# A change to a kernel

A Trainium2 kernel in raw Bass. Each change is traced through the code before it is run; then its result is given, and at the end why.

## The inputs

From the reference program:

~~~python
kernel_name = 'mk_macaron_d1_jaxref_r4_0318c1'
_drawn_inputs = setup_inputs
def setup_inputs(seed: int=0):
    np.random.seed(seed)
    _w = jnp.asarray
    def _L0_attn_setup():
        import jax, jax.numpy as jnp
        import numpy as np
        NUM_HEADS = 16
        ROPE_BASE = 10000.0
        QK_GAIN_INIT = 12.0
        EPS = 1e-06
        ROPE_MASK = jnp.asarray(np.tile([1.0, 0.0], NUM_HEADS // 2), dtype=jnp.float32)
        def _rope_cos_sin(seqlen, head_dim, dtype):
            half = head_dim // 2
            inv_freq = ROPE_BASE ** (-jnp.arange(0, half, dtype=jnp.float32) / half)
            theta = jnp.arange(seqlen, dtype=jnp.float32)[:, None] * inv_freq[None, :]
            return (jnp.cos(theta).astype(dtype), jnp.sin(theta).astype(dtype))
        def _apply_rope(t, cos, sin):
            d2 = t.shape[-1] // 2
            t1, t2 = (t[..., :d2], t[..., d2:])
            c = cos[None, :, None, :]
            s = sin[None, :, None, :]
            return jnp.concatenate([t1 * c - t2 * s, t1 * s + t2 * c], axis=-1)
        def _unit_norm(t):
            return t * jax.lax.rsqrt(jnp.sum(t * t, axis=-1, keepdims=True) + EPS)
        key = jax.random.key(seed)
        k0, k1, k2 = jax.random.split(key, 3)
        B, S, Dm = (2, 512, 512)
        x = jax.random.normal(k0, (B, S, Dm), dtype=jnp.float32)
        w_qkv = jax.random.normal(k1, (Dm, 3 * Dm), dtype=jnp.float32) * Dm ** (-0.5)
        w_out = jax.random.normal(k2, (Dm, Dm), dtype=jnp.float32) * Dm ** (-0.5)
        q_gain = jnp.full((NUM_HEADS,), QK_GAIN_INIT, dtype=jnp.float32)
        return {'x': x, 'w_qkv': w_qkv, 'w_out': w_out, 'q_gain': q_gain}
    _L0_attn_in = _L0_attn_setup()
    def _L0_ffn_setup():
        import jax, jax.numpy as jnp
        import numpy as np
        DIM_IN = 512
        DIM_HIDDEN = 2048
        key = jax.random.key(seed)
        k_x, k_g, k_u, k_d = jax.random.split(key, 4)
        s_in = 1.0 / np.sqrt(DIM_IN)
        s_hid = 1.0 / np.sqrt(DIM_HIDDEN)
        x = jax.random.normal(k_x, (4, 512, DIM_IN), dtype=jnp.float32)
        w_gate = jax.random.uniform(k_g, (DIM_HIDDEN, DIM_IN), jnp.float32, -s_in, s_in)
        w_up = jax.random.uniform(k_u, (DIM_HIDDEN, DIM_IN), jnp.float32, -s_in, s_in)
        w_down = jax.random.uniform(k_d, (DIM_IN, DIM_HIDDEN), jnp.float32, -s_hid, s_hid)
        return {'x': x, 'w_gate': w_gate, 'w_up': w_up, 'w_down': w_down}
    _L0_ffn_in = _L0_ffn_setup()
    _d = {'L0_attn_x': _L0_attn_in['x'], 'L0_attn_w_qkv': _L0_attn_in['w_qkv'], 'L0_attn_w_out': _L0_attn_in['w_out'], 'L0_attn_q_gain': _L0_attn_in['q_gain'], 'L0_ffn_w_gate': _L0_ffn_in['w_gate'], 'L0_ffn_w_up': _L0_ffn_in['w_up'], 'L0_ffn_w_down': _L0_ffn_in['w_down']}
    _x0 = _d['L0_attn_x']
    _d['L0_attn_x'] = jax.random.normal(jax.random.fold_in(jax.random.key(seed), 1), (8, 512, 512), dtype=_x0.dtype)
    del _x0
    return _d
def setup_inputs(seed=0):
    import zlib
    import numpy as np
    out = dict(_drawn_inputs(seed))
    spreads = {'L0_attn_q_gain': (12.0, 0.2)}
    factors = {}
    for name, (base, spread) in spreads.items():
        noise = np.random.default_rng([zlib.crc32(name.encode()), seed]).standard_normal(out[name].shape)
        drawn = base * np.exp(spread * noise) if base else spread * noise
        out[name] = jnp.asarray(drawn.astype(out[name].dtype))
    for name, factor in factors.items():
        out[name] = (out[name] * factor).astype(out[name].dtype)
    return out
~~~

## The kernel

This version passes the check below. Parts that the changes do not touch are left out, as marked.

~~~python
import concourse.bass as bass
from concourse import mybir
from concourse.alu_op_type import AluOpType as ALU
ACT = mybir.ActivationFunctionType
AX_X = mybir.AxisListType.X
RMAX = bass.bass_isa.ReduceOp.max
F32, F16, BF16, I32 = mybir.dt.float32, mybir.dt.float16, mybir.dt.bfloat16, mybir.dt.int32
P = 128
B, S, D, H = 8, 512, 512, 16
HD = D // H
HID = 2048
KC = D // P
TT = S // P
HC = HID // P
HH = H // 2
TH = S // 2
GH = 4
ST = 3 * HD
MR = 2 * GH
# ... lines 20 to 23 left out
LEAST = 2.0 ** -60
MASKED = -1e36
EXP_BITS = 0x7F800000
LN2 = 0.6931471805599453
def build(nc, x, w_qkv, w_out, q_gain, w_gate, w_up, w_down, rope, out):
    def sb(name, cols, dt):
        return nc.alloc_sbuf_tensor(name, [P, cols], dt)
    WG = sb("WG", 2 * KC * HID, F16)[:, :].rearrange("p (s k n) -> p s k n", s=2, k=KC)
    WU = sb("WU", 2 * KC * HID, F16)[:, :].rearrange("p (s k n) -> p s k n", s=2, k=KC)
    WD = sb("WD", 2 * HC * D, F16)[:, :].rearrange("p (s k n) -> p s k n", s=2, k=HC)
# ... lines 34 to 36 left out
    for name, words in (("xa", TT * D), ("xt", KC * S), ("ffn", 2 * TH + 2 * TH), ("xn", D), ("qt", HH * S // 2),
# ... lines 38 to 49 left out
    xa = words("xa").rearrange("p (t d) -> p t d", t=TT)
    xb = words("xb").rearrange("p (t d) -> p t d", t=TT)
    X = [xa, xb]
# ... lines 53 to 67 left out
    ropeU = words("work", 4 * D, D // 2)
    ropeV = words("work", 4 * D + D // 2, D // 2)
    STK = halves("work", 5 * D, HH * ST).rearrange("p (h c) -> p h c", h=2 * HH)
    fH = [words("ffn", TH * i, TH) for i in range(2)]
    HP = [[halves("ffn", 2 * TH + TH * q + TH // 2 * i, TH // 2) for q in range(2)] for i in range(2)]
    FAR = HC - 2
    far = arena[:, place["qt"][0] + D:place["qt"][0] + D + FAR * TH].bitcast(F16).rearrange("p (j s n) -> p j s n", j=FAR, s=2)
    def H2(j):
# ... lines 76 to 81 stand in the diff
    WDflat = WD.rearrange("p s k n -> p (s k n)").bitcast(F32)
    RAWD = [WDflat[:, HID * i:HID * (i + 1)] for i in range(4)]
    RAWO = words("xb")
    ident = sb("ident", P, F32)
    ident16 = sb("ident16", P, F16)
    identb = sb("identb", P, BF16)
    maskq = sb("maskq", P, BF16)
    ropet = sb("ropet", TT * 64, F32)
    ropev = ropet[:, :].rearrange("p (t c) -> p t c", t=TT)
    gain = sb("gain", 5 * H, F32)
# ... lines 92 to 98 stand in the diff
    qmax = sb("qmax", KC, F32)
    pick = sb("pick", GH, F32)
    dmax = sb("dmax", HC, F32)
    pgs = sb("pgs", HC, F32)
    gmax = sb("gmax", 3, F32)
    gall = sb("gall", 3, F32)
    gpow = sb("gpow", 3, F32)
    grec = sb("grec", 3, F32)
# ... lines 107 to 121 left out
    def ps(b, a=0, n=512):
        return psum[:, b * 512 + a:b * 512 + a + n]
    def ps16(b):
        return psum[:, b * 512:(b + 1) * 512].bitcast(F16)
    def wd_bank(m):
        return (0, 1, 2, 6, 7)[m % 5]
    QSEG = {3: 0, 2: 512, 0: 896, 1: 1024}
    KSEG = {0: 0, 1: 512, 3: 896, 2: 1024}
# ... lines 130 to 136 stand in the diff
        st_hi st_lo qt_ps kt_ps qt_ev kt_ev s1_ps smax_done mst_done mt_ps mt_copied mrow_done
        s2_ps exp_done cut_done phi_done plo_done pv_ps y_read ynorm_done yt_ps yt_hi yt_lo op_ps
        gu_ps tanh_done a_done gated h_hi h_lo down_done dve_chain pool_chain"""
    s = {n: nc.alloc_semaphore(n) for n in names.split()}
    STEPS = 2 * HC
    PARK = nc.dram_tensor("park", (2, TH, D), F32, kind="Internal").ap()
    EARLY, LATER = (2, 0, 1), (B - 3, 1, 0)
    HALVES = [(0, 0, 0), (0, 0, 1), EARLY, (1, 0, 0), (1, 0, 1), (0, 1, 0), (0, 1, 1), (2, 0, 0)]
# ... lines 145 to 147 left out
    steps = [(b, f, HC * th + c) for b, f, th in HALVES for c in range(HC)]
# ... lines 149 to 152 left out
        p, th = slot(b, u, t // 2)
        return X[p][:, 2 * th + t % 2, :]
    def xt_of(b, u, t):
        p, th = slot(b, u, t // 2)
        return XT[p][:, :, :, th * TH + t % 2 * P:th * TH + (t % 2 + 1) * P]
    def ffn_units(j):
# ... lines 159 to 162 left out
        units = [gate, up, down] if i % HC == 0 else [down, gate, up]
        if HC < j <= n:
            units[0] = units[0] + [("gated", j - 1)]
            units[1] = units[1] + [("parts", j - 1)]
        if down and i % HC == HC - 1:
# ... lines 168 to 171 left out
    def order():
        o = []
        pieces = []
        for j in range(HC):
            pieces += [[("gate", j)] + [("gated", j - 1)] * (j > 0), [("up", j)] + [("parts", j - 1)] * (j > 0)]
        pieces += [[("down", 0), ("gated", HC - 1)], [("down", 1), ("parts", HC - 1)]] + [[("down", j)] for j in range(2, HC - 2)]
        pieces += [piece for j in range(HC, len(steps) + 2) for piece in ffn_units(j)]
# ... lines 179 to 185 left out
        def put(*stages):
            if goal["count"] is not None:
                return
            for stage in stages:
                seen[stage] = at[0]
                o.append(stage)
                held[0] = stage[0] == "values" or held[0] and stage[0] != "y out"
        def normalize(after, b, u, tiles):
            stage = {}
            for i, t in enumerate(tiles):
                for n, name in zip(PACE, ("stats", "norm", "turn", "split")):
                    stage.setdefault(3 * i + n, []).append((name, b, u, t))
            for n in range(max(stage) + 1):
                side.append((after, sorted(stage.get(n, []), key=lambda x: ("split", "turn", "norm", "stats").index(x[0]))))
        def next_side():
            _, stages = side.pop(0)
            put(*stages)
            turned[:] = [stage for stage in stages if stage[0] == "turn"]
        def beside():
            if side and at[0] >= side[0][0] and not (held[0] and "turn" in [name for name, *_ in side[0][1]]):
                next_side()
        def piece(light=True):
            if at[0] == len(pieces) or goal["count"] is not None:
                return
            for name, j in [stage for stage in pieces[at[0]] if stage[0] == "gate"]:
                b, f, i = steps[j]
                while i % HC == 0 and ("split", b, 2 * f, 2 * (i // HC) + 1) not in seen:
                    next_side()
            put(*pieces[at[0]])
            at[0] += 1
            if later and at[0] >= later[0][0]:
                put(later.pop(0)[1])
            for name, j in [stage for stage in pieces[at[0] - 1] if stage[0] == "residual"]:
                b, f, i = steps[j]
                th = i // HC
                tiles = (2 * th, 2 * th + 1)
                if (b, f, th) == EARLY:
                    put(("store", "x1", b, th))
                    later.append((at[0] + 3, ("load", "x", 1, 1)))
# ... lines 225 to 227 left out
                else:
                    put(("store", "out", b, th))
                    after = {(0, 1): (2, 1, 1), (B - 2, 0): (B - 3, 2, 0)}.get((b, th), (b + 2, 0, th))
                    if after[0] < B and (b, f, th) != LATER:
                        later.append((at[0] + 3, ("load", ("x", "x1", "x2")[after[1]], after[0], after[2])))
# ... lines 233 to 244 left out
        def bank3(*stages):
            while turned and goal["count"] is None:
                piece()
            put(*stages)
# ... lines 249 to 251 left out
        def projections(b, hf, w):
            for t in range(TT + 1):
                if t < TT:
                    until(("split", b, 1, t))
                    put(("qkv", b, hf, t))
                if t:
                    put(("unit", b, hf, t - 1))
                if t < TT:
                    put(("qk out", b, hf, t))
                fill(w["qk"] if t else w["qk first"])
                if t == 0 and hf:
                    bank3(("y turn", b, 0, 1))
                if t < TT:
                    put(("v out", b, hf, t))
                if t == TT:
                    fill(w["ends"])
                if t:
                    put(("stack", b, hf, t - 1))
                    fill(w["stack"])
                    bank3(("stack turn", b, hf, t - 1), ("stack out", b, hf, t - 1))
# ... lines 272 to 274 left out
        def maxima(b, hf, h, w):
            put(("scores max", b, hf, h))
            for bank in range(3):
                fill(w, False)
                put(("row max", b, hf, h, bank))
        def max_group(b, hf, g, w):
            put(("maxima", b, hf, g))
            fill(w["maxima"])
            bank3(("max rows", b, hf, g))
            fill(w["max rows"])
            put(("max rows copy", b, hf, g))
        def heads(b, hf, w):
# ... lines 287 to 289 left out
            for h in range(HH):
                put(("scores", b, hf, h), ("exp", b, hf, h, 0))
                fill(w["scores"])
                put(("exp", b, hf, h, 1))
                if h:
                    bank3(("values", b, hf, h - 1))
                fill(w["exp"])
                put(("exp high", b, hf, h, 0))
                if h:
                    put(("y out", b, hf, h - 1))
                fill(w["high"])
                put(("exp high", b, hf, h, 1))
                if h:
                    put(("y norm", b, hf, h - 1))
                put(("exp low", b, hf, h, 0))
                fill(w["low"], False)
                put(("exp low", b, hf, h, 1))
                if h == GH:
                    bank3(("y turn", b, hf, 0))
# ... lines 309 to 314 left out
            if hf == 0:
                bank3(("values", b, hf, HH - 1))
                fill(w["end values"])
                put(("y out", b, hf, HH - 1), ("y norm", b, hf, HH - 1))
        def out(b, w):
            put(("out part", b, 0))
            bank3(("values", b, 1, HH - 1))
            fill(w["out 0"])
            put(("y out", b, 1, HH - 1), ("y norm", b, 1, HH - 1), ("out part", b, 1))
            fill(w["out 1"])
            bank3(("y turn", b, 1, 1))
            put(("out part", b, 2))
            fill(w["out 2"])
            for t in range(TT - 1):
                put(("out", b, t), ("out residual", b, t))
# ... lines 330 to 332 left out
            put(("out part", b, TT - 1), ("out", b, TT - 1), ("out residual", b, TT - 1))
            if b == B - 3:
                put(("store", "x2", b, 0))
                if goal["count"] is None:
                    later.append((at[0] + 3, ("load", "x", B - 1, 0)))
        def attention(b):
            w = FEW if b in SHORT else MANY
            for hf in range(2):
# ... lines 341 to 359 stand in the diff
        late.update({37 + 2 * k: [("magnitude", 0, k)] for k in range(KC)})
        late.update({45: [("magnitude", 1, 0)], 47: [("scales", 0, 0)], 50: [("weights", 1, 0)]})
        late.update({53 + 2 * g: [("pickers", g)] for g in range(GH)})
        late.update({52 + 4 * k: [("weights", 0, k)] for k in range(KC)})
        while ("split", 0, 1, 1) not in seen or at[0] < first_piece[2, 0, HC] - 12:
            piece()
            put(*late.get(at[0], []))
# ... lines 367 to 369 left out
        for b in range(B):
# ... lines 371 to 375 left out
            end = first_piece[b, 1, 0 if b != B - 3 else HC] - 3 * LEFT
# ... lines 377 to 388 left out
    MANY = {"qk": 1.88, "qk first": 1, "ends": 3, "stack": 2, "v first": 1.25, "turned": 1, "max first": 0.4,
            "maxima": 1, "max rows": 1, "scores": 1, "exp": 1.5, "high": 1, "low": 1, "max": 1,
            "head": 1, "end": 1, "end values": 1, "out 0": 1, "out 1": 2, "out 2": 1, "out 3": 1}
    FEW = {"qk": 1, "qk first": 2, "ends": 2.4, "stack": 2, "v first": 1, "turned": 1, "max first": 0.32,
           "maxima": 1, "max rows": 1, "scores": 0.8, "exp": 1.2, "high": 0.8, "low": 0.8, "max": 0.56,
           "head": 0.56, "end": 1, "end values": 1, "out 0": 1.25, "out 1": 1.25, "out 2": 1, "out 3": 1.5}
    ORDER = order()
    norms = [stage[1:] for stage in ORDER if stage[0] == "norm"]
    place_of_norm = {norm: k for k, norm in enumerate(norms)}
# ... lines 398 to 401 left out
    def head_no(b, hf, h):
        return b * H + hf * HH + h
# ... lines 404 to 412 left out
    def loaded(what):
        th = 0 if what in LOADS[0] else 1
        return f"x_in{th}", 16 * (LOADS[th].index(what) + 1)
    def stored(what):
        th = 0 if what in STORES[0] else 1
        return f"stored{th}", 16 * (STORES[th].index(what) + 1)
    def run(stages):
        for stage in ORDER:
            if stage[0] in stages:
                stages[stage[0]](*stage[1:])
    with nc.Block() as block:
        @block.sync
# ... lines 425 to 440 stand in the diff
            sp.wait_ge(s["w_tr"], 8)
            sp.dma_start(RAWO.rearrange("p (k n) -> p k n", k=KC), w_out.rearrange("(k p) n -> p k n", p=P)).then_inc(s["out_in"], 16)
            sp.wait_ge(s["pro_lo"], 1)
            sp.wait_ge(s["xn_done"], TT)
            sp.dma_start(xb[:, 0:2, :], half_of(x[1], 0)).then_inc(s["x_in0"], 16)
            sp.dma_start(xb[:, 2:4, :], half_of(x[2], 1)).then_inc(s["x_in1"], 16)
            def store(kind, b, th):
                what = kind, b, th
                if kind == "out":
                    name, k = half_done(b, 1, th)
                    sp.wait_ge(s[name], k)
                    (p, at), to = slot(b, 2, th), half_of(out[b], th)
                elif kind == "x1":
                    name, k = half_done(b, 0, th)
                    sp.wait_ge(s[name], k)
                    (p, at), to = slot(b, 0, th), PARK[0].rearrange("(t p) d -> p t d", p=P)
                else:
                    sp.wait_ge(s["x2_done"], TT * b + 2 * th + 2)
                    (p, at), to = (b % 2, th), PARK[1].rearrange("(t p) d -> p t d", p=P)
                sp.dma_start(to, X[p][:, 2 * at:2 * at + 2, :]).then_inc(s[stored(what)[0]], 16)
            def load(kind, b, th):
                what = kind, b, th
                if kind == "x1":
                    name, k = stored(what)
                    sp.wait_ge(s[name], k)
                    gone, at, of = ("out", 0, 1), (b % 2, th), PARK[0].rearrange("(t p) d -> p t d", p=P)
                elif kind == "x2":
                    name, k = stored(what)
                    sp.wait_ge(s[name], k)
                    gone, at, of = ("out", B - 2, 0), slot(b, 2, th), PARK[1].rearrange("(t p) d -> p t d", p=P)
                else:
                    gone = {(1, 1): ("x1", 2, 1), (B - 1, 0): ("x2", B - 3, 0)}.get((b, th), ("out", b - 2, th))
                    at, of = slot(b, 0, th), half_of(x[b], th)
                name, k = stored(gone)
                sp.wait_ge(s[name], k)
                p, half = at
                sp.dma_start(X[p][:, 2 * half:2 * half + 2, :], of).then_inc(s[loaded(what)[0]], 16)
            run({"store": store, "load": load})
            for th in range(2):
                sp.wait_ge(s[f"stored{th}"], 16 * len(STORES[th]))
        @block.gpsimd
        def _(pool):
            n = [0]
            def link(ins):
                n[0] += 1
                ins.then_inc(s["pool_pro"], 1)
                pool.wait_ge(s["pool_pro"], n[0])
            for m in (ident, ident16, identb, maskq):
                link(nc.gpsimd.memset(m[:, :], 0.0))
            link(nc.gpsimd.memset(mhalf[:, :], -0.5))
            rows = pick[ST:ST + MR, :]
            link(nc.gpsimd.memset(rows, 4096.0))
            link(nc.gpsimd.affine_select(out=rows, in_=rows, compare_op=ALU.is_ge, fill=0.0, base=0, pattern=[[-2, GH]], channel_multiplier=1))
            link(nc.gpsimd.affine_select(out=rows, in_=rows, compare_op=ALU.is_ge, fill=0.0, base=1, pattern=[[2, GH]], channel_multiplier=-1))
            link(nc.gpsimd.memset(mst[:, :], 0.0))
            link(nc.gpsimd.memset(halves("v"), 1.0))
            for m in (ident, ident16, identb):
                link(nc.gpsimd.affine_select(out=m[:, :], in_=m[:, :], compare_op=ALU.not_equal, fill=1.0,
                                             base=0, pattern=[[-1, P]], channel_multiplier=1))
            nc.gpsimd.affine_select(out=maskq[:, :], in_=maskq[:, :], compare_op=ALU.is_ge, fill=MASKED,
                                    base=0, pattern=[[-1, P]], channel_multiplier=1).then_inc(s["c_made"], 1)
# ... lines 502 to 507 stand in the diff
            def qkv_out(b, hf, t):
                c = slice(16 * (t % 2), 16 * (t % 2) + 16)
                pool.wait_ge(s["ssq_ready"], tile_no(b, hf, t) + 1)
                nc.gpsimd.tensor_tensor(rn[:, c], ss2[:, c], mhalf[:, :], ALU.pow).then_inc(s["r_ready"], 1)
            def rotate(b, hf, t):
                pool.wait_ge(s["qn_done"], tile_no(b, hf, t) + 1)
                ev = qn[t % 2].rearrange("p (e o c) -> p e o c", o=2, c=HD)[:, :, 0, :]
# ... lines 515 to 517 left out
                def table(a, w):
                    return ropev[:, t, a:a + w].unsqueeze(1).broadcast_to([P, HH, w])
                nc.gpsimd.tensor_tensor(U, ev, table(0, HD), ALU.mult)
                nc.gpsimd.tensor_tensor(W[:, :, 0:hw], ev[:, :, hw:HD], table(HD, hw), ALU.mult)
                turns[0] += 1
                nc.gpsimd.tensor_tensor(W[:, :, hw:HD], ev[:, :, 0:hw], table(HD + hw, hw), ALU.mult).then_inc(s["pool_chain"], 1)
                pool.wait_ge(s["pool_chain"], turns[0])
                nc.gpsimd.tensor_tensor(ev, U, W, ALU.add).then_inc(s["rope_done"], 1)
            def exp(b, hf, h, m):
# ... lines 527 to 531 left out
                if m:
                    zero(P32[:, KSEG[1]:KSEG[1] + P].unsqueeze(1), 1)
                    zero(P32[:, KSEG[3]:KSEG[3] + 2 * P].rearrange("p (a n) -> p a n", a=2), 2).then_inc(s["cut_done"], 1)
                else:
                    zero(P32[:, 0:P].unsqueeze(1), 1).then_inc(s["cut_done"], 1)
            def wd_scales(*_):
                pool.wait_ge(s["gmax_in"], 1)
                nc.gpsimd.partition_all_reduce(gall[:, 0:1], gmax[:, 0:1], P, RMAX).then_inc(s["gmax_all"], 1)
# ... lines 540 to 551 stand in the diff
            def w_out(j):
                act.wait_ge(s["w_tr"], j + 1)
                W = WG if j < 4 else WU
                for k in range(KC):
                    nc.scalar.activation(W[:, 0, k, (j % 4) * 512:(j % 4 + 1) * 512], ps((j % 2) * 4 + k), ACT.Copy).then_inc(s["w_hi"], 1)
            def wait(name, k):
                act.wait_ge(s[name], k)
            def wd_out(m):
# ... lines 560 to 562 left out
            def wd_parts(k):
                act.wait_ge(s["scales"], 1)
# ... lines 565 to 570 left out
            def split(b, u, t):
                act.wait_ge(s["xt_ps"], place_of_norm[b, u, t] + 1)
                th = t // 2
                if (b, u, th) == (1, 0, 1):
                    act.wait_ge(s["gu_ps"], place_of_step[2, 0, 2 * HC - 1] + 1)
                elif (b, u, th) == (2, 1, 1):
                    act.wait_ge(s["gu_ps"], place_of_step[0, 1, 2 * HC - 1] + 1)
                elif (b, u, th) == (B - 1, 0, 0):
                    act.wait_ge(s["op_ps"], TT * (B - 2))
                elif (b, u, th) == (B - 3, 2, 0):
                    act.wait_ge(s["gu_ps"], place_of_step[B - 2, 1, HC - 1] + 1)
                elif u == 0 and b > 1 and (b, th) != (2, 1):
                    act.wait_ge(s["gu_ps"], place_of_step[b - 2, 1, HC * (th + 1) - 1] + 1)
# ... lines 584 to 613 left out
            def exp(b, hf, h, m):
# ... lines 615 to 618 left out
                nc.scalar.activation(P32[:, c], ps(0, 0, SW)[:, c], ACT.Exp, bias=lnbias[:, 0:1], scale=hscale[:, c1:c1 + 1]).then_inc(s["exp_done"], 1)
# ... lines 620 to 628 left out
            def gated(j):
                c = steps[j][2] % HC
# ... lines 631 to 633 left out
                nc.scalar.activation(fH[j % 2], ps(4 + j % 2, 0, TH), ACT.Tanh, scale=tscale[:, c:c + 1]).then_inc(s["tanh_done"], 1)
            def parts(j):
                act.wait_ge(s["gated"], j + 1)
                if j >= HC:
                    act.wait_ge(s["down_done"], j - 1)
                nc.scalar.activation(H2(j)[0], fH[j % 2], ACT.Copy).then_inc(s["h_hi"], 1)
            def weights(out_, k):
                if out_:
                    act.wait_ge(s["scales"], 2)
# ... lines 643 to 646 left out
            run({"pickers": pickers, "w rows": scale_rows, "w out": w_out, "wd out": wd_out, "wd parts": wd_parts, "split": split, "qk out": qk_out, "v out": v_out, "stack": stack, "stack out": stack_out, "max rows": max_rows,
                 "weights": weights, "exp": exp, "exp high": exp_high, "y turn": y_turn, "gated": gated, "parts": parts})
        @block.vector
        def _(dve):
            V_ = nc.vector
            n = [0]
            def link(ins):
                n[0] += 1
                ins.then_inc(s["dve_pro"], 1)
                dve.wait_ge(s["dve_pro"], n[0])
            def power_of_two(out, in_):
# ... lines 658 to 686 stand in the diff
                dve.wait_ge(s[name], k)
            def chained(ins):
                links[0] += 1
                ins.then_inc(s["dve_chain"], 1)
                dve.wait_ge(s["dve_chain"], links[0])
            def stats(b, u, t):
                th = t // 2
# ... lines 694 to 698 left out
                    dve.wait_ge(s["x1_done"], half_done(b, 0, th)[1] - 1 + t % 2)
                else:
                    wait(*loaded(("x", b, th)))
                chained(V_.bn_stats(stat[:, 6 * t:6 * t + 6], x_of(b, u, t)))
                chained(V_.bn_aggr(mv[:, 2 * t:2 * t + 2], stat[:, 6 * t:6 * t + 6]))
                V_.tensor_scalar(var2[:, t:t + 1], mv[:, 2 * t + 1:2 * t + 2], LN_EPS, 2.0 ** -18, ALU.add, ALU.mult).then_inc(s["var_ready"], 1)
            xn_reader = [None, None]
# ... lines 706 to 711 stand in the diff
                V_.tensor_scalar(xn[i], x_of(b, u, t), mv[:, 2 * t:2 * t + 1], rstd[:, t:t + 1], ALU.subtract, ALU.mult).then_inc(s["xn_done"], 1)
            def split(b, u, t):
                dve.wait_ge(s["xt_hi"], place_of_norm[b, u, t] + 1)
                xt = xt_of(b, u, t)
                V_.tensor_tensor(xt[:, 1], ps(3).rearrange("p (k n) -> p k n", k=KC), xt[:, 0], ALU.subtract).then_inc(s["xt_lo"], 1)
            def gated(j):
                g, u = ps(4 + j % 2, 0, TH), ps(4 + j % 2, TH, TH)
                dve.wait_ge(s["tanh_done"], j + 1)
                V_.scalar_tensor_tensor(out=fH[j % 2], in0=fH[j % 2], scalar=1.0, in1=g, op0=ALU.add, op1=ALU.mult).then_inc(s["a_done"], 1)
                dve.wait_ge(s["a_done"], j + 1)
                V_.scalar_tensor_tensor(out=fH[j % 2], in0=fH[j % 2], scalar=2.0 ** -50, in1=u, op0=ALU.mult, op1=ALU.mult).then_inc(s["gated"], 1)
            def parts(j):
                dve.wait_ge(s["h_hi"], j + 1)
                V_.tensor_tensor(H2(j)[1], fH[j % 2], H2(j)[0], ALU.subtract).then_inc(s["h_lo"], 1)
            def residual(j):
                b, f, i = steps[j]
                dve.wait_ge(s["down_done"], j + 1)
                name, _ = half_done(b, f, i // HC)
                for t in (2 * (i // HC), 2 * (i // HC) + 1):
                    V_.scalar_tensor_tensor(out=x_of(b, 2 * f, t), in0=ps(6 + t % 2), scalar=unscale[:, 0:1], in1=x_of(b, 2 * f, t),
                                            op0=ALU.mult, op1=ALU.add).then_inc(s[name], 1)
            def qk_out(b, hf, t):
                c = slice(16 * (t % 2), 16 * (t % 2) + 16)
                dve.wait_ge(s["sq_done"], tile_no(b, hf, t) + 1)
                chained(V_.tensor_reduce(ss[:, c], qn[t % 2].rearrange("p (h c) -> p h c", c=HD), AX_X, ALU.add))
                V_.tensor_scalar(ss2[:, c], ss[:, c], QK_EPS, 2.0 ** -24, ALU.add, ALU.mult).then_inc(s["ssq_ready"], 1)
            def v_out(b, hf, t):
                dve.wait_ge(s["vhi_done"], tile_no(b, hf, t) + 1)
                V_.scalar_tensor_tensor(out=V[:, t, :, 0:HD], in0=ps(1, 0, 256).rearrange("p (h c) -> p h c", c=HD), scalar=2.0 ** -17,
                                        in1=V[:, t, :, HD:2 * HD], op0=ALU.mult, op1=ALU.subtract).then_inc(s["vlo_done"], 1)
            def unit(b, hf, t):
# ... lines 743 to 745 left out
                chained(V_.tensor_tensor(rn[:, 16 * b2:16 * b2 + HH], rn[:, 16 * b2:16 * b2 + HH], gain[:, 4 * H + hf * HH:4 * H + (hf + 1) * HH], ALU.mult))
                V_.tensor_tensor(qn[b2].rearrange("p (h c) -> p h c", c=HD), qs[b2].rearrange("p (h c) -> p h c", c=HD),
                                 rn[:, 16 * b2:16 * b2 + 16].unsqueeze(2).broadcast_to([P, 2 * HH, HD]), ALU.mult).then_inc(s["qn_done"], 1)
# ... lines 749 to 758 left out
            def row_max(b, hf, h, bank):
                dve.wait_ge(s["s1_ps"], 3 * head_no(b, hf, h) + bank + 1)
                for t in QBANKS[bank]:
                    ins = V_.tensor_reduce(mnegv[:, t, h:h + 1], ps(0, QSEG[t], (t + 1) * P), AX_X, ALU.max, negate=True)
                ins.then_inc(s["smax_done"], 1)
            def maxima(b, hf, g):
# ... lines 765 to 769 left out
                chained(V_.tensor_scalar(mstv[:, :, :, 0], src, 2.0 ** -12, None, ALU.mult))
                V_.scalar_tensor_tensor(out=mstv[:, :, :, 1], in0=src, scalar=2.0 ** -12, in1=mstv[:, :, :, 0], op0=ALU.mult, op1=ALU.subtract).then_inc(s["mst_done"], 1)
            def max_rows(b, hf, g):
                dve.wait_ge(s["mt_copied"], group_no(b, hf, g) + 1)
                V_.tensor_copy(QT[ST:ST + MR, g * GH + 1:(g + 1) * GH, :],
                               QT[ST:ST + MR, g * GH, :].unsqueeze(1).broadcast_to([MR, GH - 1, S])).then_inc(s["mrow_done"], 1)
# ... lines 776 to 781 left out
            def y_out(b, hf, h):
# ... lines 783 to 789 left out
                V_.reciprocal(yrec[:, h % GH * TT:(h % GH + 1) * TT], yp[:, :, 2 * HD]).then_inc(s["dve_chain"], 1)
                chained(V_.tensor_copy(yv, yp[:, :, 0:HD]))
                V_.tensor_tensor(yv, yp[:, :, HD:2 * HD], yv, ALU.add).then_inc(s["y_read"], 1)
            def y_norm(b, hf, h):
                dve.wait_ge(s["y_read"], head_no(b, hf, h) + 1)
                yv, rec = Yf[:, :, h % GH, :], yrec[:, h % GH * TT:(h % GH + 1) * TT]
                V_.tensor_tensor(yv, yv, rec.unsqueeze(2).broadcast_to([P, TT, HD]), ALU.mult).then_inc(s["ynorm_done"], 1)
# ... lines 797 to 799 left out
            def out_residual(b, t):
                dve.wait_ge(s["op_ps"], TT * b + t + 1)
                x_t = X[b % 2][:, t, :]
                V_.scalar_tensor_tensor(out=x_t, in0=ps(OUT_BANK[t]), scalar=unscale[:, 2:3], in1=x_t, op0=ALU.mult, op1=ALU.add).then_inc(s["x2_done"], 1)
            def wd_max(q):
                dve.wait_ge(s["dn_st"], 4 * q + 4)
                pro_link(V_.tensor_reduce(dmax[:, 4 * q:4 * q + 4], WD32[q], AX_X, ALU.max, apply_absolute_value=True))
                if q == 3:
                    pro_link(V_.tensor_tensor(pgs[:, :], dmax[:, :], pgu[:, :], ALU.mult))
                    V_.tensor_reduce(gmax[:, 0:1], pgs[:, :], AX_X, ALU.max).then_inc(s["gmax_in"], 1)
            def wd_scales(*_):
                dve.wait_ge(s["gmax_all"], 1)
                power_of_two(gpow[:, 0:1], gall[:, 0:1])
                pro_link(V_.reciprocal(grec[:, 0:1], gpow[:, 0:1]))
                pro_link(V_.tensor_scalar(unscale[:, 0:1], gpow[:, 0:1], 2.0 ** -14, None, ALU.mult))
                pro_link(V_.tensor_scalar(gscale[:, 0:1], grec[:, 0:1], 2.0 ** 13, None, ALU.mult))
                V_.tensor_scalar(pgs[:, :], pgu[:, :], gscale[:, 0:1], None, ALU.mult).then_inc(s["scales"], 1)
                dve.wait_ge(s["scales"], 1)
            def wd_parts(k):
                dve.wait_ge(s["wd_hi"], k + 1)
                V_.scalar_tensor_tensor(out=WD[:, 1, k, :], in0=WD32[k // 4][:, k % 4, :], scalar=pgs[:, k:k + 1], in1=WD[:, 0, k, :], op0=ALU.mult, op1=ALU.subtract).then_inc(s["wd_lo"], 1)
            def magnitude(out_, k):
                wait("out_in" if out_ else "qkv_in", 16)
                if out_:
                    pro_link(V_.tensor_reduce(gmax[:, 2:3], RAWO, AX_X, ALU.max, apply_absolute_value=True))
                else:
                    pro_link(V_.tensor_reduce(qmax[:, k:k + 1], RAWQ[:, k], AX_X, ALU.max, apply_absolute_value=True))
            def scales(*_):
                V_.tensor_reduce(gmax[:, 1:2], qmax[:, :], AX_X, ALU.max).then_inc(s["gmax_in"], 2)
                dve.wait_ge(s["gmax_all"], 2)
                power_of_two(gpow[:, 1:3], gall[:, 1:3])
                pro_link(V_.reciprocal(grec[:, 1:3], gpow[:, 1:3]))
                pro_link(V_.tensor_scalar(unscale[:, 1:2], gpow[:, 1:2], 2.0 ** -22, None, ALU.mult))
                pro_link(V_.scalar_tensor_tensor(out=unscale[:, 2:3], in0=gpow[:, 1:2], scalar=2.0 ** -18, in1=gpow[:, 2:3], op0=ALU.mult, op1=ALU.mult))
                V_.tensor_scalar(gscale[:, 1:3], grec[:, 1:3], 2.0 ** 13, None, ALU.mult).then_inc(s["scales"], 1)
                dve.wait_ge(s["scales"], 2)
            def weights(out_, k):
                dve.wait_ge(s["pro_hi"], 1 if out_ else k + 2)
# ... lines 838 to 844 stand in the diff
        @block.tensor
        def _(pe):
            T_ = nc.tensor
            def three(o, lhs, rhs, first, last):
                T_.matmul(o, lhs(0), rhs(0), start=first, stop=False)
                T_.matmul(o, lhs(0), rhs(1), start=False, stop=False)
                return T_.matmul(o, lhs(1), rhs(0), start=False, stop=last)
# ... lines 852 to 858 stand in the diff
                    wait(*reader[bank])
                reader[bank] = last
            def turn(b, u, t):
                k, bank = place_of_norm[b, u, t], 3
                pe.wait_ge(s["xn_done"], k + 1)
                take(bank, "xt_lo", k + 1)
                for kc in range(KC):
                    ins = T_.transpose(ps(bank, kc * P, P), xn[xn_of(b, u, t)][:, kc * P:(kc + 1) * P], ident[:, :])
                ins.then_inc(s["xt_ps"], 1)
            def w_turn(j):
                pe.wait_ge(s["wscaled"], j + 1)
# ... lines 870 to 875 stand in the diff
            def wd_turn(m):
                q, t = m // 4, m % 4
                if m == 0:
                    pe.wait_ge(s["down_in"], 64)
                    pe.wait_ge(s["w_lo"], 32)
                if m >= 5:
                    pe.wait_ge(s["dn_st"], m - 4)
# ... lines 883 to 885 left out
            def half_product(j, W, at):
                b, f, i = steps[j]
                c = i % HC
                p, th = slot(b, 2 * f, i // HC)
                for kc in range(KC):
                    ins = three(ps(4 + j % 2, at, TH), lambda q: W[:, q, kc, c * P:(c + 1) * P],
                                lambda q: XT[p][:, q, kc, th * TH:(th + 1) * TH], kc == 0, kc == KC - 1)
                return ins
            def gate(j):
# ... lines 895 to 900 stand in the diff
            def up(j):
                half_product(j, WU, TH).then_inc(s["gu_ps"], 1)
            def down(j):
                c = steps[j][2] % HC
                pe.wait_ge(s["h_lo"], j + 1)
                if j < HC:
                    pe.wait_ge(s["wd_lo"], j + 1)
                if j and c == 0:
                    b, f, i = steps[j - 1]
                    wait(*half_done(b, f, i // HC))
                for t in range(2):
                    ins = three(ps(6 + t), lambda q: H2(j)[q][:, t * P:(t + 1) * P], lambda q: WD[:, q, c, :], c == 0, c == HC - 1)
                ins.then_inc(s["down_done"], 1)
            def qkv(b, hf, t):
# ... lines 915 to 920 left out
                elif hf:
                    pe.wait_ge(s["phi_done"], 2 * head_no(b, 1, 0))
                    reader[2] = None
# ... lines 924 to 938 left out
            def stack_turn(b, hf, t):
                i = tile_no(b, hf, t)
                pe.wait_ge(s["st_lo"], i + 1)
                take(2, "qt_ev", i + 1)
# ... lines 943 to 945 left out
                take(3, "kt_ev", i + 1)
# ... lines 947 to 966 left out
            def max_rows(b, hf, g):
                k = group_no(b, hf, g)
                pe.wait_ge(s["mst_done"], k + 1)
                take(3, "mt_copied", k + 1)
# ... lines 971 to 987 left out
            def values(b, hf, h):
                k = head_no(b, hf, h)
                pe.wait_ge(s["plo_done"], 2 * (k + 1))
                take(3, "y_read", k + 1)
# ... lines 992 to 997 left out
            def y_turn(b, hf, g):
                k = group_no(b, hf, g)
                pe.wait_ge(s["ynorm_done"], GH * (k + 1))
                take(3, "yt_lo", k + 1)
# ... lines 1002 to 1015 left out
            def out_product(b, t):
                pe.wait_ge(s["yt_lo"], group_no(b + 1, 0, 0))
                out_chunks(b, t, [KC - 1]).then_inc(s["op_ps"], 1)
                if t == 3:
                    reader[2] = "x2_done", TT * b + 4
            run({"w turn": w_turn, "wd turn": wd_turn, "turn": turn, "gate": gate, "up": up, "down": down, "qkv": qkv, "stack turn": stack_turn, "scores max": scores_max,
                 "max rows": max_rows, "scores": scores, "values": values, "y turn": y_turn,
# ... lines 1023 to 1031 left out
def kernel(**inputs):
# ... lines 1033 to 1037 left out
    for name in _INS:
        a = np.ascontiguousarray(inputs[name])
        arrays[f"in_{name}"] = a
        args.append(nc.dram_tensor(f"in_{name}", a.shape, F32, kind="ExternalInput").ap())
    arrays["rope_table"] = rope_table()
    args.append(nc.dram_tensor("rope_table", (S, 64), F32, kind="ExternalInput").ap())
    args.append(nc.dram_tensor("out", (B, S, D), F32, kind="ExternalOutput").ap())
# ... lines 1045 to 1047 left out
~~~

## The check

Each version is built for the chip and then run in the instruction-level simulator with its race detector on. The run must end, and the outputs must be finite and agree with the reference within bounds. A version can fail by a data race, a semaphore race, a deadlock, NaN or inf, wrong values, a read of memory that it has not written, or a refusal by the build. The simulator fills memory that was never written with NaN and refuses most reads of bytes that still belong to an earlier tile.

## Change 1, to the kernel above

~~~diff
--- before.py
+++ after.py
@@ -76,6 +76,7 @@
         return [far[:, j, q] for q in range(2)] if j < FAR else HP[j % 2]
     RAW = [arena[:, 2048 * (i + 1):2048 * (i + 2)].rearrange("p (i d) -> p i d", i=4) for i in range(4)]
     wide = WQ.rearrange("p s k n -> p (s k n)").bitcast(F32), WO.rearrange("p s k n -> p (s k n)").bitcast(F32)
+    FOLD = [wide[0][:, 1024 * i:1024 * (i + 1)].rearrange("p (i n) -> p i n", i=4) for i in range(2)]
     WD32 = [wide[q // 3][:, q % 3 * 4 * D:(q % 3 + 1) * 4 * D].rearrange("p (k n) -> p k n", n=D) for q in range(4)]
     assert at - KC * 3 * D >= place["work"][0] and place["kt"][0] + place["kt"][1] >= place["qt"][0] + D + FAR * TH
     RAWQ = arena[:, at - KC * 3 * D:at].rearrange("p (k n) -> p k n", k=KC)
@@ -92,7 +93,6 @@
     hscale = sb("hscale", H, F32)
     wmax = sb("wmax", 32, F32)
     wpow = sb("wpow", 32, F32)
-    wrec = sb("wrec", 32, F32)
     wscale = sb("wscale", 32, F32)
     tscale = sb("tscale", HC, F32)
     pgu = sb("pgu", HC, F32)
@@ -130,7 +130,7 @@
     QBANKS, KBANKS = ((3,), (2, 0), (1,)), ((0,), (1, 3), (2,))
     PCOLS = (slice(0, 512), slice(512, SW))
     OUT_BANK = (2, 0, 1, 2)
-    names = """c_in raw0 raw1 raw2 raw3 down_in qkv_in out_in c_made wscaled wsent w_tr w_hi w_lo
+    names = """c_in raw0 raw1 raw2 raw3 down_in qkv_in out_in c_made folded wscaled wsent w_tr w_hi w_lo
         dn_tr dn_st gmax_in gmax_all scales wd_hi wd_lo sel_done pro_hi pro_lo dve_pro pool_pro
         x_in0 x_in1 stored0 stored1 x1_done x2_done out_ready var_ready rstd_ready xn_done xt_ps xt_hi xt_lo
         qk_ps v_ps qs_done sq_done vhi_done vlo_done ssq_ready r_ready qn_done rope_done
@@ -341,19 +341,27 @@
                 projections(b, hf, w)
                 heads(b, hf, w)
             out(b, w)
-        put(("w scales", 0), ("w rows", 0), ("w scales", 1))
+        put(("w fold", 1), ("w scales", 0), ("w rows", 0), ("w fold", 2), ("w scales", 1))
         for j in range(8):
+            if j == 6:
+                put(("split", 0, 0, 0))
+            if j + 3 < 8:
+                put(("w fold", j + 3))
             if j + 2 < 8:
                 put(("w scales", j + 2))
             if j + 1 < 8:
                 put(("w rows", j + 1))
             put(("w turn", j))
+            if j == 4:
+                put(("stats", 0, 0, 0), ("stats", 0, 0, 1))
+            if j == 5:
+                put(("norm", 0, 0, 0), ("turn", 0, 0, 0), ("norm", 0, 0, 1))
             if j == 7:
-                put(("stats", 0, 0, 0), ("stats", 0, 0, 1), ("norm", 0, 0, 0), ("turn", 0, 0, 0), ("norm", 0, 0, 1))
+                put(("turn", 0, 0, 1), ("split", 0, 0, 1))
             put(("w out", j))
-        put(("split", 0, 0, 0), ("turn", 0, 0, 1), ("split", 0, 0, 1))
         normalize(24, 0, 0, (2, 3))
         late = {n + 1: [("wd turn", n), ("wd out", n)] + [("wd max", n // 4)] * (n % 4 == 3) for n in range(HC)}
+        late[3].append(("gains",))
         late[19] = [("wd scales", 0)]
         for k in range(HC):
             late[20 + k] = [("wd parts", k)]
@@ -425,16 +433,20 @@
         def _(sp):
             def half_of(batch, th):
                 return batch[th * TH:(th + 1) * TH, :].rearrange("(t p) d -> p t d", p=P)
-            sp.dma_start(ropev, rope.rearrange("(t p) c -> p t c", p=P)).then_inc(s["c_in"], 16)
-            sp.dma_start(gain[:, 0:H], q_gain.rearrange("(a n) -> a n", a=1).broadcast_to([P, H])).then_inc(s["c_in"], 16)
             for j in range(8):
-                w = (w_gate if j < 4 else w_up)[(j % 4) * 512:(j % 4 + 1) * 512, :]
+                w = (w_gate if j < 4 else w_up)[(j % 4) * 512:(j % 4 + 1) * 512, :].rearrange("(i p) d -> p i d", p=P)
                 if j >= 4:
                     sp.wait_ge(s["w_tr"], j - 3)
-                sp.dma_start(RAW[j % 4], w.rearrange("(i p) d -> p i d", p=P)).then_inc(s[f"raw{j % 4}"], 16)
-                if j in (4, 5):
-                    th = j - 4
-                    sp.dma_start(xa[:, 2 * th:2 * th + 2, :], half_of(x[0], th)).then_inc(s[f"x_in{th}"], 16)
+                if j == 0:
+                    for i in (0, 2):
+                        sp.dma_start(RAW[0][:, i:i + 2, :], w[:, i:i + 2, :]).then_inc(s["raw0"], 16)
+                else:
+                    sp.dma_start(RAW[j % 4], w).then_inc(s[f"raw{j % 4}"], 16)
+                if j == 3:
+                    for th in range(2):
+                        sp.dma_start(xa[:, 2 * th:2 * th + 2, :], half_of(x[0], th)).then_inc(s[f"x_in{th}"], 16)
+                    sp.dma_start(ropev, rope.rearrange("(t p) c -> p t c", p=P)).then_inc(s["c_in"], 16)
+                    sp.dma_start(gain[:, 0:H], q_gain.rearrange("(a n) -> a n", a=1).broadcast_to([P, H])).then_inc(s["c_in"], 16)
             for t in range(4):
                 sp.dma_start(RAWD[t], w_down[t * P:(t + 1) * P, :]).then_inc(s["down_in"], 16)
             sp.dma_start(RAWQ, w_qkv.rearrange("(k p) n -> p k n", p=P)).then_inc(s["qkv_in"], 16)
@@ -502,6 +514,11 @@
             def wait(name, k):
                 pool.wait_ge(s[name], k)
             turns = [0]
+            def fold(j):
+                pool.wait_ge(s[f"raw{j % 4}"], 16 * (j // 4 + 1 + (j % 4 == 0)))
+                if j > 2:
+                    pool.wait_ge(s["wsent"], j)
+                nc.gpsimd.tensor_tensor(FOLD[j % 2], RAW[j % 4][:, :, 0:256], RAW[j % 4][:, :, 256:512], ALU.abs_max).then_inc(s["folded"], 1)
             def stats(b, u, t):
                 pool.wait_ge(s["var_ready"], place_of_norm[b, u, t] + 1)
                 nc.gpsimd.tensor_tensor(rstd[:, t:t + 1], var2[:, t:t + 1], mhalf[:, 0:1], ALU.pow).then_inc(s["rstd_ready"], 1)
@@ -540,12 +557,14 @@
             def scales(*_):
                 pool.wait_ge(s["gmax_in"], 3)
                 nc.gpsimd.partition_all_reduce(gall[:, 1:3], gmax[:, 1:3], P, RMAX).then_inc(s["gmax_all"], 1)
-            run({"stats": stats, "qk out": qkv_out, "unit": rotate, "exp": exp, "wd scales": wd_scales, "scales": scales})
+            run({"w fold": fold, "stats": stats, "qk out": qkv_out, "unit": rotate, "exp": exp, "wd scales": wd_scales, "scales": scales})
         @block.scalar
         def _(act):
             def scale_rows(j):
-                act.wait_ge(s["wsent"], j + 1)
+                act.wait_ge(s["wsent"], j + 2 if j else 1)
                 for i in range(4):
+                    if j == 0 and i == 2:
+                        act.wait_ge(s["wsent"], 2)
                     c, r = 4 * j + i, RAW[j % 4][:, i, :]
                     ins = nc.scalar.activation(r, r, ACT.Copy, scale=wscale[:, c:c + 1])
                 ins.then_inc(s["wscaled"], 1)
@@ -658,29 +677,35 @@
                 link(V_.tensor_scalar(out, in_, LEAST, None, ALU.max))
                 link(V_.tensor_scalar(out.bitcast(I32), out.bitcast(I32), EXP_BITS, None, ALU.bitwise_and))
             link(V_.memset(lnbias[:, :], 14 * LN2))
-            dve.wait_ge(s["c_in"], 32)
-            g0, g1, g2, g3, g4 = (gain[:, i * H:(i + 1) * H] for i in range(5))
-            link(V_.tensor_scalar(g1.bitcast(I32), g0.bitcast(I32), 0x7FFFFFFF, None, ALU.bitwise_and))
-            power_of_two(g2, g1)
-            link(V_.reciprocal(g3, g2))
-            link(V_.tensor_tensor(g4, g0, g3, ALU.mult))
-            link(V_.tensor_scalar(hscale[:, :], g2, 2.0 ** -24, None, ALU.mult))
             def w_scales(j):
-                c = slice(4 * j, 4 * j + 4)
-                dve.wait_ge(s[f"raw{j % 4}"], 16 * (j // 4 + 1))
-                link(V_.tensor_reduce(wmax[:, c], RAW[j % 4], AX_X, ALU.max, apply_absolute_value=True))
-                power_of_two(wpow[:, c], wmax[:, c])
-                link(V_.reciprocal(wrec[:, c], wpow[:, c]))
-                V_.tensor_scalar(wscale[:, c], wrec[:, c], 2.0 ** 13, None, ALU.mult).then_inc(s["wsent"], 1)
+                for i in range(0, 4, 2 if j == 0 else 4):
+                    if j:
+                        c, rows = slice(4 * j, 4 * j + 4), FOLD[j % 2]
+                        dve.wait_ge(s["folded"], j)
+                    else:
+                        c, rows = slice(i, i + 2), RAW[0][:, i:i + 2, :]
+                        dve.wait_ge(s["raw0"], 8 * i + 16)
+                    link(V_.tensor_reduce(wmax[:, c], rows, AX_X, ALU.max, apply_absolute_value=True))
+                    link(V_.tensor_scalar(wpow[:, c], wmax[:, c], LEAST, 2.0 ** -13, ALU.max, ALU.mult))
+                    link(V_.tensor_scalar(wpow[:, c].bitcast(I32), wpow[:, c].bitcast(I32), EXP_BITS, None, ALU.bitwise_and))
+                    V_.reciprocal(wscale[:, c], wpow[:, c]).then_inc(s["wsent"], 1)
+                if j == 7:
+                    link(V_.tensor_scalar(tscale[:, :], wpow[:, 0:HC], 2.0 ** -10, None, ALU.mult))
+                    link(V_.scalar_tensor_tensor(out=pgu[:, :], in0=wpow[:, 0:HC], scalar=2.0 ** 31, in1=wpow[:, HC:2 * HC], op0=ALU.mult, op1=ALU.mult))
             def w_out(j):
                 W = WG if j < 4 else WU
                 for k in range(KC):
                     dve.wait_ge(s["w_hi"], 4 * j + k + 1)
                     c = slice((j % 4) * 512, (j % 4 + 1) * 512)
                     V_.tensor_tensor(W[:, 1, k, c], ps((j % 2) * 4 + k), W[:, 0, k, c], ALU.subtract).then_inc(s["w_lo"], 1)
-                if j == 7:
-                    link(V_.tensor_scalar(tscale[:, :], wpow[:, 0:HC], 2.0 ** -23, None, ALU.mult))
-                    link(V_.scalar_tensor_tensor(out=pgu[:, :], in0=wpow[:, 0:HC], scalar=2.0 ** 5, in1=wpow[:, HC:2 * HC], op0=ALU.mult, op1=ALU.mult))
+            def gains(*_):
+                dve.wait_ge(s["c_in"], 32)
+                g0, g1, g2, g3, g4 = (gain[:, i * H:(i + 1) * H] for i in range(5))
+                link(V_.tensor_scalar(g1.bitcast(I32), g0.bitcast(I32), 0x7FFFFFFF, None, ALU.bitwise_and))
+                power_of_two(g2, g1)
+                link(V_.reciprocal(g3, g2))
+                link(V_.tensor_tensor(g4, g0, g3, ALU.mult))
+                link(V_.tensor_scalar(hscale[:, :], g2, 2.0 ** -24, None, ALU.mult))
             pro_link = link
             links = [0]
             def wait(name, k):
@@ -706,6 +731,8 @@
             def norm(b, u, t):
                 k, i = place_of_norm[b, u, t], xn_of(b, u, t)
                 dve.wait_ge(s["rstd_ready"], k + 1)
+                if (b, u, t) == (0, 0, 0):
+                    dve.wait_ge(s["w_tr"], 6)
                 if xn_reader[i]:
                     wait(*xn_reader[i])
                 xn_reader[i] = "xt_ps", k + 1
@@ -838,7 +865,7 @@
                 W, raw, c = ((WO, RAWO, 2) if out_ else (WQ[:, :, k:k + 1], RAWQ[:, k], 1))
                 V_.scalar_tensor_tensor(out=W[:, 1].rearrange("p k n -> p (k n)"), in0=raw, scalar=gscale[:, c:c + 1],
                                         in1=W[:, 0].rearrange("p k n -> p (k n)"), op0=ALU.mult, op1=ALU.subtract).then_inc(s["pro_lo"], 1)
-            run({"w scales": w_scales, "w out": w_out, "wd max": wd_max, "wd scales": wd_scales, "wd parts": wd_parts, "magnitude": magnitude, "scales": scales, "weights": weights,
+            run({"gains": gains, "w scales": w_scales, "w out": w_out, "wd max": wd_max, "wd scales": wd_scales, "wd parts": wd_parts, "magnitude": magnitude, "scales": scales, "weights": weights,
                  "stats": stats, "norm": norm, "split": split, "gated": gated, "parts": parts, "residual": residual,
                  "qk out": qk_out, "v out": v_out, "unit": unit, "stack": stack, "stack out": stack_out, "row max": row_max,
                  "maxima": maxima, "max rows copy": max_rows, "exp low": exp_low, "y norm": y_norm, "y out": y_out, "y turn": y_turn, "out residual": out_residual})
@@ -852,7 +879,7 @@
             pe.wait_ge(s["c_made"], 1)
             def wait(name, k):
                 pe.wait_ge(s[name], k)
-            reader = {2: None, 3: ("w_lo", 28)}
+            reader = {2: None, 3: ("w_lo", 20)}
             scored = [None]
             def take(bank, *last):
                 if reader[bank]:
@@ -870,6 +897,8 @@
                 if j >= 2:
                     pe.wait_ge(s["w_lo"], 4 * (j - 1))
                 for k in range(KC):
+                    if j == 6 and k == 3:
+                        take(3, "w_lo", 28)
                     for i in range(4):
                         ins = T_.transpose(ps((j % 2) * 4 + k, i * P, P), RAW[j % 4][:, i, k * P:(k + 1) * P], ident[:, :])
                 ins.then_inc(s["w_tr"], 1)
@@ -895,6 +924,8 @@
                 b, f, i = steps[j]
                 if j >= 2:
                     pe.wait_ge(s["gated"], j - 1)
+                if j in (0, 1, 12):
+                    pe.wait_ge(s["w_lo"], 29 + j if j < 2 else 32)
                 if i % HC == 0:
                     pe.wait_ge(s["xt_lo"], place_of_norm[b, 2 * f, 2 * (i // HC) + 1] + 1)
                 half_product(j, WG, 0)
~~~

### Trace

1. The diff, in order.
- `FOLD`: two 1024-word views in the first 2048 words of `wide[0]` (the WQ bytes, also `WD32[0]`).
- `wrec` is removed and semaphore `folded` added.
- `order()`: "w fold" 1..7 added. Stats, norm, turn and split of tiles 0 and 1 of batch 0 move into the w loop at j=4..7. "gains" goes to `late[3]`.
- sync: rope and gain loads move after weight 3, x[0] with them. Weight 0 is split into two DMAs, both on `raw0`.
- gpsimd: `fold`.
- scalar: `scale_rows` waits `wsent` j+2, with a half wait for j=0.
- vector: `w_scales` rewritten, `tscale`/`pgu` moved, `gains` moved, `norm` waits `w_tr` 6.
- tensor: `reader[3]` starts at `w_lo` 20. `take(3, "w_lo", 28)` is added in turn 6, and `gate` waits `w_lo` for j 0, 1, 12.

2. FOLD space. `wide[0]` holds 2·4·1536/2 = 6144 words. FOLD[0] is words 0..1023 and FOLD[1] is 1024..2047, each viewed as [4, 256], which matches `RAW[...][:, :, 0:256]`. Does WD32[0] overwrite it early? `wd_turn(0)` waits `w_lo` 32. DVE issues the last `w_lo` increments in `w_out(7)`, which follows `w_scales(7)`, and that already finished a linked reduce of FOLD[1]. No overlap in time.

3. Fold counts. `fold(j)` waits `16 * (j // 4 + 1 + (j % 4 == 0))`. j=1: raw1 16. j=4: 16·3 = 48, and raw0 gets 16+16+16. j=7: raw3 32. All are full totals. For slot reuse, `fold(3)` waits `wsent` 3. `w_scales(0)` gives 2 and each later j gives one, so `wsent` is j+2 after `w_scales(j)`; 3 means FOLD[1] was read by `w_scales(1)`. `fold(7)` waits 7, which is `w_scales(5)`. `dve.wait_ge(s["folded"], j)` matches folds 1..j. The operands are SBUF fp32 of equal shape. The Trainium skill does not say whether gpsimd takes `abs_max`.

4. Rows. `scale_rows(j)` overwrites RAW after `wsent` j+2, which follows `folded` j, so fold has read the raw values. For j=0, rows 0,1 follow `wsent` 1 and rows 2,3 follow `wsent` 2. Loading weight 4 into RAW[0] waits `w_tr` 1, after all of those. Closed.

5. Scales. `wpow` is now max·2^-13 masked to its exponent, and its reciprocal is 2^13/p, as before. `tscale`: 2^-23·2^13 = 2^-10. `pgu`: 2^5·2^26 = 2^31. Both agree. `LEAST` scaled is 2^-73, still normal. The two instructions for `tscale` and `pgu` read `wpow`, whose last write was linked. `w_scales(7)` comes before `w_out(7)` on DVE, and `gate(0)` waits `w_lo` 29, so the later tanh finds `tscale` written.

6. The split load of weight 0. On sync:
`for i in (0, 2): sp.dma_start(RAW[0][:, i:i + 2, :], w[:, i:i + 2, :]).then_inc(s["raw0"], 16)`.
No wait stands between them, so both are in flight together, each adding 16 to `raw0`. DVE on its first trip (i=0) executes `dve.wait_ge(s["raw0"], 8 * i + 16)` = 16, then reduces `RAW[0][:, 0:2, :]`. Second trip, i=2: 32, the full total.

7. Can 16 be met by anything but the first DMA? The Trainium skill's DMA page says the 16 is made of separate increments per SDMA engine, that two DMAs on one engine are unordered in their completion across engines, and that with two DMAs in flight on one semaphore a wait for the first's multiple can pass before it has landed. For a full 16-engine transfer, engines 0..7 may have posted both DMAs' increments (8+8 = 16) while engines 8..15 have posted none. The wait then passes with partitions of rows 0,1 not landed. Nothing else orders the reduce: `wsent` comes after it, and `link` orders only DVE's own instructions. The wait of 16 can be met by different increments.

8. Do other DMA semaphores in the printed code wait for a part while more are in flight? `down_in` is waited at 64, its full four. `c_in` is waited at 32, its full two. `raw1..raw3` get their second DMA only after `w_tr`, which follows use of the first. The halves of x[0] use `x_in0` and `x_in1` separately, and the later x[1] half waits `xn_done` TT, after the first was consumed. The partial wait in step 6 is new with this change.

9. Bank 3. `turn(0,0,0)` follows w turn 5 on PE; w turn 4 wrote banks 0..3 and is cleared by `w_lo` 20, the new initial reader. It then sets the reader to `xt_lo` 1. w turn 6 at k=3 takes bank 3, waiting `xt_lo` 1, and leaves `w_lo` 28 for `turn(0,0,1)`. DVE's `split(0,0,0)` precedes its w out 6, so no cycle. ScalarE's split precedes w rows 7, and PE turn 6 needs only `wscaled` 7, given by w rows 6 earlier. No cycle.

10. Gate banks. w turn 7 used banks 4..7. Gate 0 on bank 4 waits `w_lo` 29, the k=0 evacuation; gate 1 on bank 5 waits 30. Banks 6 and 7 are covered by 32 at gate 12, before the first down, and by `wd_turn(0)`. Closed.

11. Arena. XT[0] would fall on RAW[0] (words 2048..4095) if xa is first at 0. `split(0,0,0)` writes it after `xt_ps` 1, which follows w turn 5 and hence turn 4, the last reader of RAW[0]. `norm(0,0,0)` waits `w_tr` 6, which frees RAW[0] and RAW[1]. RAW[2] and RAW[3] are still live; the second xn buffer's place is left out, so no finding rests on it.

12. Moved gains. `late[3]` puts them on DVE before any unit or exp stage. They wait `c_in` 32. Rope reads on gpsimd come after `qn_done`, whose DVE work follows that wait. Closed.

13. Weighing. Folds, banks, scales and gains close on printed lines. What remains is the `raw0` wait of 16 with two DMAs in flight. It is reached at the first DVE weight stage, before any later doubt, and its form is a wait that increments of either DMA can satisfy. A stale read of RAW[0] would be its consequence. The forecast is a semaphore race on `raw0`.

Verdict before the run: it fails with a semaphore race (chance of passing: 22 in 100).

### Result

The version was refused by the build.

~~~text
AssertionError: tensor_tensor on nc.gpsimd: abs_max with in0 dt.float32, in1 dt.float32 and out dt.float32 has no Pool-engine datapath: with a floating-point out the Pool engine runs only pow, or add, subtract and mult on floating-point inputs (neuron-cc: NCC_IBIR766 "the Pool engine only supports pow/add/subtract/mult for float TensorTensor", or NCC_IXCG966 / NCC_IXCG083 when in0 is a 32- or 64-bit integer); use nc.vector.tensor_tensor
  line 493, in build: @block.gpsimd
  line 560, in _: run({"w fold": fold, "stats": stats, "qk out": qkv_out, "unit": rotate, "exp": exp, "wd scales": wd_scales, "scales": scales})
  line 430, in run: stages[stage[0]](*stage[1:])
  line 521, in fold: nc.gpsimd.tensor_tensor(FOLD[j % 2], RAW[j % 4][:, :, 0:256], RAW[j % 4][:, :, 256:512], ALU.abs_max).then_inc(s["folded"], 1)
~~~

## Why change 1 failed

Another version passed the same check. Against the failing version (the hunks that bear on the fault; one other is left out):

~~~diff
--- before.py
+++ after.py
@@ -76,7 +76,6 @@
         return [far[:, j, q] for q in range(2)] if j < FAR else HP[j % 2]
     RAW = [arena[:, 2048 * (i + 1):2048 * (i + 2)].rearrange("p (i d) -> p i d", i=4) for i in range(4)]
     wide = WQ.rearrange("p s k n -> p (s k n)").bitcast(F32), WO.rearrange("p s k n -> p (s k n)").bitcast(F32)
-    FOLD = [wide[0][:, 1024 * i:1024 * (i + 1)].rearrange("p (i n) -> p i n", i=4) for i in range(2)]
     WD32 = [wide[q // 3][:, q % 3 * 4 * D:(q % 3 + 1) * 4 * D].rearrange("p (k n) -> p k n", n=D) for q in range(4)]
     assert at - KC * 3 * D >= place["work"][0] and place["kt"][0] + place["kt"][1] >= place["qt"][0] + D + FAR * TH
     RAWQ = arena[:, at - KC * 3 * D:at].rearrange("p (k n) -> p k n", k=KC)
@@ -130,7 +129,7 @@
     QBANKS, KBANKS = ((3,), (2, 0), (1,)), ((0,), (1, 3), (2,))
     PCOLS = (slice(0, 512), slice(512, SW))
     OUT_BANK = (2, 0, 1, 2)
-    names = """c_in raw0 raw1 raw2 raw3 down_in qkv_in out_in c_made folded wscaled wsent w_tr w_hi w_lo
+    names = """c_in raw0 half0 raw1 raw2 raw3 down_in qkv_in out_in c_made wscaled wsent w_tr w_hi w_lo
         dn_tr dn_st gmax_in gmax_all scales wd_hi wd_lo sel_done pro_hi pro_lo dve_pro pool_pro
         x_in0 x_in1 stored0 stored1 x1_done x2_done out_ready var_ready rstd_ready xn_done xt_ps xt_hi xt_lo
         qk_ps v_ps qs_done sq_done vhi_done vlo_done ssq_ready r_ready qn_done rope_done
@@ -341,12 +340,10 @@
                 projections(b, hf, w)
                 heads(b, hf, w)
             out(b, w)
-        put(("w fold", 1), ("w scales", 0), ("w rows", 0), ("w fold", 2), ("w scales", 1))
+        put(("w scales", 0), ("w rows", 0), ("w scales", 1))
         for j in range(8):
             if j == 6:
                 put(("split", 0, 0, 0))
-            if j + 3 < 8:
-                put(("w fold", j + 3))
             if j + 2 < 8:
                 put(("w scales", j + 2))
             if j + 1 < 8:
@@ -514,11 +511,6 @@
             def wait(name, k):
                 pool.wait_ge(s[name], k)
             turns = [0]
-            def fold(j):
-                pool.wait_ge(s[f"raw{j % 4}"], 16 * (j // 4 + 1 + (j % 4 == 0)))
-                if j > 2:
-                    pool.wait_ge(s["wsent"], j)
-                nc.gpsimd.tensor_tensor(FOLD[j % 2], RAW[j % 4][:, :, 0:256], RAW[j % 4][:, :, 256:512], ALU.abs_max).then_inc(s["folded"], 1)
             def stats(b, u, t):
                 pool.wait_ge(s["var_ready"], place_of_norm[b, u, t] + 1)
                 nc.gpsimd.tensor_tensor(rstd[:, t:t + 1], var2[:, t:t + 1], mhalf[:, 0:1], ALU.pow).then_inc(s["rstd_ready"], 1)
@@ -557,7 +549,7 @@
             def scales(*_):
                 pool.wait_ge(s["gmax_in"], 3)
                 nc.gpsimd.partition_all_reduce(gall[:, 1:3], gmax[:, 1:3], P, RMAX).then_inc(s["gmax_all"], 1)
-            run({"w fold": fold, "stats": stats, "qk out": qkv_out, "unit": rotate, "exp": exp, "wd scales": wd_scales, "scales": scales})
+            run({"stats": stats, "qk out": qkv_out, "unit": rotate, "exp": exp, "wd scales": wd_scales, "scales": scales})
         @block.scalar
         def _(act):
             def scale_rows(j):
@@ -680,11 +672,11 @@
             def w_scales(j):
                 for i in range(0, 4, 2 if j == 0 else 4):
                     if j:
-                        c, rows = slice(4 * j, 4 * j + 4), FOLD[j % 2]
-                        dve.wait_ge(s["folded"], j)
+                        c, rows = slice(4 * j, 4 * j + 4), RAW[j % 4]
+                        dve.wait_ge(s[f"raw{j % 4}"], 16 * (j // 4 + 1))
                     else:
                         c, rows = slice(i, i + 2), RAW[0][:, i:i + 2, :]
-                        dve.wait_ge(s["raw0"], 8 * i + 16)
+                        dve.wait_ge(s["half0" if i else "raw0"], 16)
                     link(V_.tensor_reduce(wmax[:, c], rows, AX_X, ALU.max, apply_absolute_value=True))
                     link(V_.tensor_scalar(wpow[:, c], wmax[:, c], LEAST, 2.0 ** -13, ALU.max, ALU.mult))
                     link(V_.tensor_scalar(wpow[:, c].bitcast(I32), wpow[:, c].bitcast(I32), EXP_BITS, None, ALU.bitwise_and))
~~~

The build stops at the first call of `fold`: `nc.gpsimd.tensor_tensor(FOLD[j % 2], RAW[j % 4][:, :, 0:256], RAW[j % 4][:, :, 256:512], ALU.abs_max)`. `FOLD` is a float32 view through `wide[0]`, and the message gives both `RAW` inputs and the output as dt.float32. The deciding rule comes from the message: with a floating-point output the Pool engine's tensor_tensor runs only pow, or add, subtract and mult on floating-point inputs. `abs_max` is none of these. The first stage that `run` meets in ORDER for gpsimd is ("w fold", 1), so the refusal comes before any later Pool stage is traced.

The repair deletes `fold`, its entry in `run`, its `put` stages, `FOLD` and `folded`. For j > 0, `w_scales` again reduces `RAW[j % 4]` on the Vector engine with `apply_absolute_value=True`, waiting `raw{j % 4}` at `16 * (j // 4 + 1)`. That cures the refusal, since no Pool `abs_max` remains.

The same repair also gives the second half of weight 0 its own semaphore `half0`, which has nothing to do with the message.

On a chip. The build refuses this version, so no program exists and nothing reaches a chip.

The trace in hindsight. Step 3 went wrong. It met the deciding call, wrote that the skill "does not say whether gpsimd takes `abs_max`", and moved on with the counts, so the operand's legality was left open and then dropped: step 13 says "Folds ... close". The printed code gave a warning: every other Pool `tensor_tensor` uses `ALU.pow`, `ALU.mult` or `ALU.add`, and the `abs_max` call was the one new operation on that engine. That is a hint; the rule itself is in the message.

Steps 6 and 7 describe a real fault that the build never let run: `raw0` waited at 16 with two unordered DMAs in flight, which the DMA page warns against. The passing version does not have it; it waits `half0` and `raw0` at 16 each. Whether the checker would have reported it was not tested. Step 13 and the verdict made this race the outcome, which was wrong: the build refused the `abs_max` call before any wait could run.

Step 7's phrase "unordered in their completion across engines" is loosely worded for two DMAs "on one engine"; the page's point is that different engines finish independently. Step 11 left the second xn buffer open, and the passing version keeps that code.

To carry over. When a change moves elementwise work to the Pool engine, check the ALU operation together with the input and output dtypes before any counts: a float tensor_tensor there is limited to pow, add, subtract and mult. An operand's legality left open must be carried into the verdict.
